# A change to a kernel

A Trainium2 kernel in raw Bass. Each change is traced through the code before it is run; then its result is given, and at the end why.

## The inputs

From the reference program:

~~~python
kernel_name = 'mk_decoder_preln_d2_seqx_r4_6996e3'
~~~

The reference program's inputs, by name, type and shape:

~~~text
x: float32 [32, 128, 256]
ctx_1024: float32 [32, 128, 256]
fside_BxS2_0: float32 [32, 128]
L0_attn_Wq: float32 [256, 256]
L0_attn_bq: float32 [256]
L0_attn_Wk: float32 [256, 256]
L0_attn_bk: float32 [256]
L0_attn_Wv: float32 [256, 256]
L0_attn_bv: float32 [256]
L0_attn_Wo: float32 [256, 256]
L0_attn_bo: float32 [256]
L0_attn_scale: float32 [1]
L0_xattn_Wq_w: float32 [256, 256]
L0_xattn_Wq_b: float32 [256]
L0_xattn_Wk_w: float32 [256, 256]
L0_xattn_Wk_b: float32 [256]
L0_xattn_Wv_w: float32 [256, 256]
L0_xattn_Wv_b: float32 [256]
L0_ffn_router_w: float32 [256, 8]
L0_ffn_router_b: float32 [8]
L0_ffn_expert_w: float32 [8, 256, 256]
L0_ffn_expert_b: float32 [8, 256]
L1_attn_W_qkv: float32 [256, 768]
L1_attn_W_out: float32 [256, 256]
L1_xattn_Wq: float32 [256, 256]
L1_xattn_Wkv: float32 [256, 512]
L1_xattn_Wo: float32 [256, 256]
L1_xattn_q_norm_w: float32 [16]
L1_xattn_k_norm_w: float32 [16]
L1_ffn_clip_x: float32 [1]
L1_ffn_clip_down: float32 [1]
L1_ffn_w_gate: float32 [704, 256]
L1_ffn_w_up: float32 [704, 256]
L1_ffn_w_down: float32 [256, 704]
~~~

## The kernel

This version passes the check below. Parts that the changes do not touch are left out, as marked.

~~~python
import numpy as np
import concourse.bass as bass
from concourse import mybir
from contextlib import ExitStack
F32 = mybir.dt.float32
BF16 = mybir.dt.bfloat16
F32R = mybir.dt.float32r
U32 = mybir.dt.uint32
I32 = mybir.dt.int32
ALU = mybir.AluOpType
ACT = mybir.ActivationFunctionType
AX = mybir.AxisListType
B, S, D = 32, 128, 256
P = 128
KC = D // P
H, HD = 16, 16
# ... lines 17 to 31 left out
ROW_BUFS = 8
# ... lines 33 to 35 left out
def waits(eng, sem, value):
    if isinstance(value, int) and value <= 0:
        return
    eng.wait_ge(sem, value)
# ... lines 40 to 58 left out
def seq(x, b):
    if isinstance(b, int):
        return x[:, b, :]
    return x[:, bass.ds(b, 1), :].rearrange("p a d -> p (a d)")
# ... lines 63 to 66 left out
class Norm:
    def __init__(self, ctx, nc, name, sem):
        self.stats = ctx.enter_context(nc.sbuf_tensor(f"{name}_stats", [P, 2, 6], F32))
        self.mean_var = ctx.enter_context(nc.sbuf_tensor(f"{name}_mean_var", [P, 2, 2], F32))
        self.var_eps = ctx.enter_context(nc.sbuf_tensor(f"{name}_var_eps", [P, 2, 1], F32))
        self.rstd = ctx.enter_context(nc.sbuf_tensor(f"{name}_rstd", [P, 2, 1], F32))
        self.mean_done = sem("mean_done")
        self.eps_added = sem("eps_added")
        self.rstd_done = sem("rstd_done")
def norm_statistics(dve, n, k, x, b, par, waited=False):
    if not waited:
        waits(dve, n.rstd_done, b - 1)
    dve.bn_stats(n.stats[:, par, :], seq(x, b))
    dve.drain()
    dve.bn_aggr(n.mean_var[:, par, :], n.stats[:, par, :]).then_inc(n.mean_done, 1)
def norm_rstd(pool, n, k, b, par):
    pool.wait_ge(n.mean_done, b + 1)
    pool.tensor_tensor(n.var_eps[:, par, :], n.mean_var[:, par, 1:2], k.eps[:, 0:1], ALU.add).then_inc(n.eps_added, 1)
    pool.wait_ge(n.eps_added, b + 1)
    pool.tensor_tensor(n.rstd[:, par, :], n.var_eps[:, par, :], k.minus_half[:, 0:1],
                       ALU.pow).then_inc(n.rstd_done, 1)
def heads_attention(nc, name, x, k, w_in, w_out, qkv_bias=None, out_bias=None, mask=None, mask_from=(0, 0),
                    keep=None, mask_by_dve=False, rope=None, batch_rope=None, ctx_t=None, scale=1.0,
                    loads=(), x_arrives={}, pool_after=None, fold=None, fill=None,
                    gathered=None, fetch=None):
    XN, PR, QK, SC, PV = 1, 2, 3, 4, 5
    with ExitStack() as ctx:
        sems, held = [], ExitStack()
        def sb(n, shape, dt=F32):
            return ctx.enter_context(nc.sbuf_tensor(f"{name}_{n}", shape, dt))
        def bank(n):
            return ctx.enter_context(nc.psum_tensor(f"{name}_{n}", [P, 512], F32))
        def sem(n):
            sems.append(held.enter_context(nc.semaphore(f"{name}_{n}")))
            return sems[-1]
        split = isinstance(w_in, tuple)
        rotated = rope is not None or batch_rope is not None
        late = batch_rope is not None
# ... lines 105 to 110 stand in the diff
        if x_split:
            xn_low = sb("xn_low", [P, 2, KC, S], F32R)
            xn_low_done = sem("xn_low_done")
        if ctx_t is not None:
# ... lines 115 to 120 left out
        if rotated:
            qk = sb("qk", [P, 2 * D])
            by_cos = sb("by_cos", [P, 2 * D])
            by_sin = sb("by_sin", [P, 2 * D])
            qk_rot = sb("qk_rot", [P, 2 * D])
        if late:
            squares = sb("squares", [P, 2 * D])
# ... lines 128 to 135 stand in the diff
            row_added = sem("row_added")
        q_t = sb("q_t", [P, 2, KC, S])
        k_t = sb("k_t", [P, 2, 2, KC, S])
        v = sb("v", [P, 4, H, 2 * HD])
# ... lines 140 to 144 left out
        share = sb("share", [P, H])
# ... lines 146 to 152 left out
        vm_bank, qk_bank, turn_bank, o_bank = map(bank, ("vm_bank", "qk_bank", "turn_bank", "o_bank"))
        v_p, neg_max_p = vm_bank[:, 0:D], vm_bank[:, D:D + S]
        xn_tp = (vm_bank if late else turn_bank)[:, 0:D]
        o_tp, out_p = o_bank[:, 0:D], o_bank[:, D:2 * D]
        o_rows = o_bank[:].rearrange("p (h d) -> p h d", d=2 * HD)
        (v_ready, xn_done, xn_tp_done, xn_t_done, qk_p_done, v_p_done, v_done, qk_done, cos_done,
         sin_done, rot_done, qkt_p_done, qk_t_done, scores_done, max_done, high_done, parts_done,
         max_p_done, max_t_done, shifted, exp_done, zeroed, pv_done, o_wide_done, o_rows_done,
         share_done, o_n_done, o_tp_done, o_t_done, out_p_done, x_biased, x_done) = map(sem, (
             "v_ready", "xn_done", "xn_tp_done", "xn_t_done", "qk_p_done", "v_p_done", "v_done",
# ... lines 163 to 168 left out
        def upto(n):
            return min(n, B) if isinstance(n, int) else n
        if ctx_t is None:
            @block.sync
            def _(sp):
                clear_former(sp, k)
                if fetch is not None:
                    fetch(sp)
                if fill is not None:
# ... lines 178 to 183 left out
        else:
            @block.sync
            def _(sp):
                def load(b, par):
                    waits(sp, c_low_done if split else v_p_done, b - 1)
                    src = ctx_t[b] if isinstance(b, int) else \
                        ctx_t[bass.ds(b, 1)].rearrange("a d t -> (a d) t")
# ... lines 191 to 199 left out
        def _(pe):
            for s, n in loads:
                pe.wait_ge(s, n)
            def turn_x(b, par):
                pe.wait_ge(xn_done, b + 1)
                if late:
# ... lines 206 to 215 left out
                last.then_inc(xn_tp_done, 1)
            def project_qk(b, par):
                pe.wait_ge(xn_t_done, b + 1)
                waits(pe, qk_t_done if not rotated else squared if late else qk_done, b)
# ... lines 220 to 325 left out
            def weighted_values(b, vbuf):
                pe.wait_ge(exp_done if mask is None else zeroed, 4 * b + 4)
# ... lines 328 to 372 left out
            def body(t, phase, live):
                if live(SC):
                    scores(t - SC, (phase - SC) % 2)
                if live(PV):
                    weighted_values(t - PV, (phase - PV) % 4)
                if live(XN):
                    turn_x(t - XN, (phase - XN) % 2)
                if live(PR):
                    project_qk(t - PR, (phase - PR) % 2)
                if live(PV):
                    turn_o(t - PV)
                if live(QK) and late:
                    turn_qk(t - QK)
                if live(SC):
                    turn_max(t - SC)
                    scores_turned(t - SC, (phase - SC) % 2)
# ... lines 389 to 391 left out
                if live(PR):
                    project_v(t - PR, (phase - PR) % 2)
                if live(PV):
                    project_out(t - PV)
                if live(PR) and rotated and not late:
                    turn_qk(t - PR)
                if fold is not None and isinstance(t, int) and t == B + 2:
# ... lines 399 to 401 left out
        def _(dve):
# ... lines 403 to 415 left out
            def max_parts(b):
# ... lines 417 to 420 left out
                dve.tensor_tensor(neg_max_parts[:, :, 4:8], neg_max[:],
                                  neg_max_parts[:, :, 0:4].bitcast(F32), ALU.subtract
# ... lines 423 to 428 left out
            def by_cosines(b, tab):
                dve.wait_ge(qk_done, b + 1)
                waits(dve, rot_done, b)
                cos = tab[:, 0:2 * HD].rearrange("p (a d) -> p a d", a=2)
                dve.tensor_tensor(by_cos[:].rearrange("p (a h d) -> p a h d", a=2, h=H),
# ... lines 434 to 439 stand in the diff
                    dve.memset(neg_max_parts[:].bitcast(F32), 0.0)
# ... lines 441 to 467 stand in the diff
                if live(QK) and late:
                    b = t - QK
                    dve.wait_ge(rms_done, b + 1)
                    dve.wait_ge(turned, b + 1)
                    waits(dve, qkt_p_done, b)
                    dve.tensor_tensor(qk_rot[:].rearrange("p (h d) -> p h d", d=HD),
                                      by_cos[:].rearrange("p (h d) -> p h d", d=HD),
                                      rms[:, :, None].broadcast_to([P, 2 * H, HD]),
                                      ALU.mult).then_inc(rot_done, 1)
# ... lines 477 to 479 left out
                if live(PR) and rotated and not late:
                    b = t - PR
# ... lines 482 to 485 left out
                if live(PR) and late:
                    b = t - PR
                    dve.wait_ge(squared, b + 1)
                    waits(dve, rms_done, b)
# ... lines 490 to 492 left out
                    dve.tensor_tensor(mean_sq[:], sum_sq[:], k.rms_eps[:], ALU.add).then_inc(rms_eps, 1)
                if live(PV):
                    b = t - PV
                    dve.wait_ge(o_rows_done, b + 1)
                    dve.reciprocal(share[:], o_rows[:, :, HD]).then_inc(share_done, 1)
                    dve.wait_ge(share_done, b + 1)
                    waits(dve, o_tp_done, b)
# ... lines 500 to 505 stand in the diff
                    by_cosines(t - PR, seq(batch_rope, t - PR))
                if live(XN) and x_split:
                    b = t - XN
                    dve.wait_ge(xn_t_done, b + 1)
                    waits(dve, v_p_done, b - 1)
                    dve.tensor_tensor(xn_low[:, xp, :, :].rearrange("p c t -> p (c t)"), xn_tp,
                                      xn_t[:, xp, :, :].rearrange("p c t -> p (c t)").bitcast(F32),
                                      ALU.subtract).then_inc(xn_low_done, 1)
                if live(XN) and split and late:
                    b = t - XN
                    dve.wait_ge(c_high_done, b + 1)
                    waits(dve, v_p_done, b - 1)
                    dve.tensor_tensor(c_low[:, xp, :, :].rearrange("p c t -> p (c t)"),
                                      c_t[:, xp, :, :].rearrange("p c t -> p (c t)"),
                                      c_high[:, xp, :, :].rearrange("p c t -> p (c t)").bitcast(F32),
                                      ALU.subtract).then_inc(c_low_done, 1)
                if live(PV) and turn_by_dve:
# ... lines 523 to 526 left out
                if live(PR) and rotated:
                    b = t - PR
                    dve.wait_ge(sin_done, b + 1)
                    dve.wait_ge(cos_done, b + 1)
                    if not late:
                        waits(dve, qkt_p_done, b)
# ... lines 533 to 538 stand in the diff
                    waits(dve, pv_done, 4 * b - 12)
                    if isinstance(t, int) and t == PR:
                        dve.wait_ge(v_ready, 2)
                    dve.tensor_tensor(v[:, (phase - PR) % 4, :, 0:HD],
# ... lines 543 to 545 left out
                if live(SC) and keep is not None:
                    zero_hidden(t - SC, 0)
                    zero_hidden(t - SC, 1)
                if live(PV):
                    b = t - PV
                    dve.wait_ge(out_p_done, b + 1)
                    if out_bias is not None:
                        dve.wait_ge(x_biased, b + 1)
                    dve.tensor_tensor(seq(x, b), out_p, seq(x, b), ALU.add).then_inc(x_done, 1)
                if live(SC) and keep is not None:
# ... lines 556 to 559 left out
        def _(act):
            def exps(b, g):
                act.wait_ge(shifted, 4 * b + g + 1)
                waits(act, pv_done, 4 * b)
                act.activation(probs_t[:, g, :, :].rearrange("p j s -> p (j s)"), score_banks[g][:],
                               ACT.Exp).then_inc(exp_done, 1)
            def copy_qk_t(b, par):
                src = turn_bank if rotated else qk_bank
                act.wait_ge(qkt_p_done if rotated else qk_p_done, b + 1)
                waits(act, shifted, 4 * b - 4)
                act.activation(q_t[:, par, :, :].rearrange("p c t -> p (c t)"), src[:, 0:2 * S],
                               ACT.Copy, scale=scale)
                for half, kept in enumerate((k.even_rows, k.odd_rows)):
                    last = act.activation(k_t[:, par, half, :, :].rearrange("p c t -> p (c t)"),
                                          src[:, 2 * S:4 * S], ACT.Copy, scale=kept[:, 0:1])
                last.then_inc(qk_t_done, 1)
            def body(t, phase, live):
                xp = (phase - XN) % 2
                if live(QK) and not late:
                    copy_qk_t(t - QK, (phase - QK) % 2)
                if live(XN) and ctx_t is not None and split:
                    b = t - XN
# ... lines 582 to 591 left out
                if live(XN):
                    b = t - XN
                    act.wait_ge(xn_tp_done, b + 1)
# ... lines 595 to 597 left out
                if live(PR) and late:
                    b = t - PR
# ... lines 600 to 604 left out
                    act.activation(squares[:], qk_bank[:], ACT.Square).then_inc(squared, 1)
                if live(SC):
# ... lines 607 to 609 left out
                    for j, kept in enumerate((k.even_parts, k.odd_parts)):
                        last = act.activation(neg_max_t[:, j, :], neg_max_p, ACT.Copy, scale=kept)
                    last.then_inc(max_t_done, 1)
                if live(QK) and late:
                    copy_qk_t(t - QK, (phase - QK) % 2)
                if live(SC):
                    exps(t - SC, 0)
                if live(PV) and not turn_by_dve:
                    b = t - PV
                    act.wait_ge(o_tp_done, b + 1)
                    waits(act, out_p_done, b)
                    act.activation(o_t[:].rearrange("p c t -> p (c t)"), o_tp,
                                   ACT.Copy).then_inc(o_t_done, 1)
# ... lines 623 to 628 stand in the diff
                        act.wait_ge(v_ready, 2)
                    act.wait_ge(v_p_done, b + 1)
                    waits(act, pv_done, 4 * b - 12)
                    act.activation(v[:, (phase - PR) % 4, :, 0:HD],
                                   v_p.rearrange("p (h d) -> p h d", d=HD), ACT.Copy).then_inc(v_done, 1)
                if fold is not None and isinstance(t, int) and t == B + 2:
                    act.wait_ge(fold.product_done, 1)
                    act.activation(fold.w_qk[:].rearrange("p c n -> p (c n)"), qk_bank[:], ACT.Copy)
# ... lines 637 to 642 stand in the diff
            def gather(b):
                waits(pool, row_added, b - 3)
                pool.indirect_dma_start(row_in[:, b % 4, :], None, rows_out,
# ... lines 646 to 655 stand in the diff
                    pool.tensor_tensor(seq(x, b), seq(x, b), out_bias[:], ALU.add
                                       ).then_inc(x_biased, 1)
                if live(PR) and rotated:
                    b = t - PR
                    pool.wait_ge(qk_done, b + 1)
                    waits(pool, turned if late else rot_done, b)
                    tab = rope if not late else seq(batch_rope, b)
                    sin = tab[:, 2 * HD:4 * HD].rearrange("p (a f d) -> p a f d", a=2, f=2)
                    dst = by_sin[:].rearrange("p (a h f d) -> p a h f d", a=2, h=H, f=2)
                    src = qk[:].rearrange("p (a h f d) -> p a h f d", a=2, h=H, f=2)
                    for f in range(2):
                        last = pool.tensor_tensor(dst[:, :, :, f, :], src[:, :, :, 1 - f, :],
                                                  sin[:, :, f, :][:, :, None, :].broadcast_to(
                                                      [P, 2, H, HD // 2]), ALU.mult)
                    last.then_inc(sin_done, 1)
                if live(SC) and by_position:
                    b = t - SC
                    for g in range(HG):
                        pool.wait_ge(exp_done, 4 * b + g + 1)
                        pool.tensor_tensor(arrived[:, g:g + 1], k.eps[:, 0:1], k.eps[:, 0:1], ALU.add)
                        pool.affine_select(probs_t[:, g, :, :], probs_t[:, g, :, :], [[0, 4], [1, S]],
                                           ALU.is_ge, 0.0, base=0, channel_multiplier=-1
# ... lines 678 to 694 stand in the diff
                pool_after(pool)
        blocks.close()
        hand_on(k, sems, held)
def context_attention(nc, name, x, k, w_qk, row_weights, columns, w_v, v_bias, ctx_t, loads,
                      pool_after=None):
    with ExitStack() as ctx:
        sems, held = [], ExitStack()
        def sb(n, shape, dt=F32):
            return ctx.enter_context(nc.sbuf_tensor(f"{name}_{n}", shape, dt))
        def bank(n):
            return ctx.enter_context(nc.psum_tensor(f"{name}_{n}", [P, 512], F32))
# ... lines 706 to 708 left out
        norm = Norm(ctx, nc, name, sem)
        by_weights = sb("by_weights", [P, D])
        row_sum = sb("row_sum", [P, 2, 1])
        xn = sb("xn", [P, 2, D])
# ... lines 713 to 723 left out
        xn_bank, q_bank, v_bank, score_bank, pt_bank, out_bank = map(
# ... lines 725 to 727 left out
        (xn_done, xn_tp_done, xn_t_done, q_p_done, row_sum_done, row_done, v_p_done, v_done, q_t_done,
         scores_done, max_done, shift_done, exp_done, share_done, pt_p_done, pt_done, out_p_done,
         x_done) = map(
             sem, ("xn_done", "xn_tp_done", "xn_t_done", "q_p_done", "row_sum_done", "row_done",
# ... lines 732 to 736 left out
        def _(sp):
            def load(b, buf):
                waits(sp, scores_done, b - 3)
                src = ctx_t[b] if isinstance(b, int) else \
                    ctx_t[bass.ds(b, 1)].rearrange("a d t -> (a d) t")
                sp.dma_start(c_t[:, buf, :, :], src.rearrange("(c p) t -> p c t", p=P)
                             ).then_inc(c_loaded[buf], 16)
# ... lines 744 to 750 left out
        def _(pe):
            for s, n in loads:
                pe.wait_ge(s, n)
            def body(t, phase, live):
                par, other = phase % 2, 1 - phase % 2
                if live(1):
                    b = t - 1
                    pe.wait_ge(xn_done, b + 1)
                    waits(pe, xn_t_done, b)
                    for c in range(KC):
                        last = pe.transpose(xn_tp[:, c * S:(c + 1) * S],
                                            xn[:, other, c * P:(c + 1) * P], k.ident[:])
                    last.then_inc(xn_tp_done, 1)
# ... lines 764 to 777 left out
                if live(1):
# ... lines 779 to 787 left out
                    buf = (phase - 1) % 4
                    pe.wait_ge(c_loaded[buf], 4 * (b - buf) + 16)
# ... lines 790 to 803 left out
        def _(dve):
            norm_statistics(dve, norm, k, x, 0, 0)
            def body(t, phase, live):
# ... lines 807 to 818 left out
                if live(0):
                    dve.wait_ge(norm.rstd_done, t + 1)
                    waits(dve, xn_tp_done, t - 1)
                    dve.tensor_scalar(xn[:, par, :], seq(x, t), norm.mean_var[:, par, 0:1],
                                      norm.rstd[:, par, :], ALU.subtract, ALU.mult
                                      ).then_inc(xn_done, 1)
# ... lines 825 to 839 left out
                if live(0):
                    dve.wait_ge(xn_done, t + 1)
# ... lines 842 to 846 left out
                if live(2):
                    b = t - 2
                    dve.wait_ge(exp_done, b + 1)
                    dve.reciprocal(share[:, (phase - 2) % 4, :], total[:, par, :]).then_inc(share_done, 1)
# ... lines 851 to 856 left out
                if live(3):
# ... lines 858 to 860 left out
                    dve.scalar_tensor_tensor(seq(x, b), out_bank[:, 0:D], share[:, (phase - 3) % 4, :],
                                             seq(x, b), ALU.mult, ALU.add).then_inc(x_done, 1)
            pipeline(dve, body, 4, 4)
        @block.scalar
        def _(act):
            def body(t, phase, live):
                par, other = phase % 2, 1 - phase % 2
                if live(1):
                    b = t - 1
                    act.wait_ge(xn_tp_done, b + 1)
# ... lines 871 to 881 left out
                if live(1):
# ... lines 883 to 885 left out
                    for f in range(KC):
                        last = act.activation(q_t[:, other, f, :], q_p[:, f * S:(f + 1) * S],
                                              ACT.Identity, bias=columns[:, f:f + 1],
                                              scale=D ** -0.5)
# ... lines 890 to 902 left out
def experts(nc, name, x, k, w_router, router_bias, w_experts, expert_bias, rows_in, rows_out,
            zero_filled, scattered, y_stored, slots, gates, loads, pool_after=None, act_first=None):
    with ExitStack() as ctx:
        sems, held = [], ExitStack()
        def sb(n, shape, dt=F32):
            return ctx.enter_context(nc.sbuf_tensor(f"{name}_{n}", shape, dt))
        def bank(n):
            return ctx.enter_context(nc.psum_tensor(f"{name}_{n}", [P, 512], F32))
# ... lines 911 to 914 left out
        mean_var = sb("mean_var", [P, 4, 2])
        var_eps = sb("var_eps", [P, 4, 1])
        rstd = sb("rstd", [P, 4, 1])
        xn = sb("xn", [P, ROW_BUFS, D])
# ... lines 919 to 928 left out
        before = sb("before", [P, 2, E], BF16)
# ... lines 930 to 954 left out
        (mean_done, eps_added, rstd_done, xn_done, xn_tp_done, xn_t_done, logits_p_done, logits_done,
# ... lines 956 to 958 left out
         out_done, y_done) = map(sem, (
# ... lines 960 to 982 left out
        def _(pe):
            for s, n in loads:
                pe.wait_ge(s, n)
            for t in periods:
                b = t - 1
                if 0 <= b < B:
                    pe.wait_ge(xn_done, b + 1)
# ... lines 990 to 993 left out
                    last.then_inc(xn_tp_done, 1)
# ... lines 995 to 1041 left out
        def _(dve):
            def statistics(b):
                waits(dve, rstd_done, (b - 4) // 2 + 1)
                dve.bn_stats(stats[:, b % 2, :], x[:, b, :])
            def mean_and_variance(b):
                dve.drain()
                dve.bn_aggr(mean_var[:, b % 4, :], stats[:, b % 2, :]).then_inc(mean_done, 1)
# ... lines 1049 to 1056 left out
            for t in periods:
# ... lines 1058 to 1062 left out
                if t < B:
                    dve.wait_ge(rstd_done, t // 2 + 1)
                    waits(dve, xn_tp_done, t - ROW_BUFS + 1)
                    if t >= ROW_BUFS:
                        dve.wait_ge(scattered[t % ROW_BUFS], 16 * (t // ROW_BUFS))
                    dve.tensor_scalar(xn[:, t % ROW_BUFS, :], x[:, t, :], mean_var[:, t % 4, 0:1],
                                      rstd[:, t % 4, :], ALU.subtract, ALU.mult
                                      ).then_inc(xn_done, 1)
# ... lines 1071 to 1086 left out
                if t + 3 < B:
                    waits(dve, xn_done, t)
# ... lines 1089 to 1139 left out
            dve.tensor_tensor(bias_parts[32:64, :], bias_rows[32:64, :],
                              bias_parts[32:64, :].bitcast(F32), ALU.subtract).then_inc(bias_done, 1)
# ... lines 1142 to 1150 left out
            for i in range(TILES + 1):
                if i < TILES:
                    dve.wait_ge(high_done, i + 1)
                    waits(dve, out_done, i - 1)
                    dve.tensor_tensor(xt_low[:, i % 2, :, :].rearrange("p c t -> p (c t)"),
                                      turn_banks[i % 2][:, 0:D],
                                      xt_high[:, i % 2, :, :].rearrange("p c t -> p (c t)").bitcast(F32),
                                      ALU.subtract).then_inc(low_done, 1)
# ... lines 1159 to 1161 left out
        def _(act):
            if act_first is not None:
                act_first(act)
            for b in range(B):
                act.wait_ge(xn_tp_done, b + 1)
# ... lines 1167 to 1172 left out
            act.activation(powers[:].rearrange("p b e -> p (b e)"),
                           logits[:].rearrange("p b e -> p (b e)"), ACT.Exp).then_inc(exp_done, 1)
# ... lines 1175 to 1188 left out
        def _(pool):
            def pair_rstd(j):
                pair = slice(2 * j % 4, 2 * j % 4 + 2)
                pool.wait_ge(mean_done, 2 * j + 2)
                waits(pool, xn_done, 2 * j - 2)
# ... lines 1194 to 1197 left out
                pool.tensor_tensor(rstd[:, pair, :], var_eps[:, pair, :],
                                   k.minus_half[:, 0:2, None], ALU.pow).then_inc(rstd_done, 1)
            pair_rstd(0)
            pool.wait_ge(zero_filled, 16 * FILLS)
            for t in periods:
# ... lines 1203 to 1205 left out
                if 0 <= b < B:
                    pool.wait_ge(slot_done, b + 1)
                    pool.indirect_dma_start(
                        rows_in, bass.IndirectOffsetOnAxis(ap=slots_in[:, b:b + 1], axis=0),
                        xn[:, b % ROW_BUFS, :], None).then_inc(scattered[b % ROW_BUFS], 16)
# ... lines 1211 to 1222 left out
def quantised_ffn(nc, name, x, k, w_gate, w_up, w_down, clips, out, loads):
    with ExitStack() as ctx:
        def sb(n, shape, dt=F32, c=ctx):
            return c.enter_context(nc.sbuf_tensor(f"{name}_{n}", shape, dt))
        def bank(n, c, dt=F32):
            return c.enter_context(nc.psum_tensor(f"{name}_{n}", [P, 2048 // (4 if dt == F32 else 2)], dt))
        def sem(n):
            return ctx.enter_context(nc.semaphore(f"{name}_{n}"))
# ... lines 1231 to 1261 left out
        with ExitStack() as part:
            norm = Norm(part, nc, name, sem)
# ... lines 1264 to 1268 left out
            scale = dict(gate=gate_scale, up=up_scale, down=down_scale)
# ... lines 1270 to 1317 left out
            def _(act):
                act.activation(exps[:], clips[:], ACT.Exp, scale=-1.0).then_inc(sig_exp, 1)
                for number, n in enumerate(names):
                    act.wait_ge(inverted, number + 1)
                    for c in range(shapes[n][1]):
                        last = act.activation(raw[n][:, c, :], raw[n][:, c, :], ACT.Copy, bias=ROUND,
                                              scale=inverse[n][:, c:c + 1])
# ... lines 1325 to 1348 left out
            def _(dve):
# ... lines 1350 to 1355 left out
                def body(t, par, live):
                    if live(0):
                        norm_statistics(dve, norm, k, x, t, par)
                    if live(1):
                        b = t - 1
                        dve.wait_ge(norm.rstd_done, b + 1)
                        dve.tensor_scalar(seq(flat, b), seq(x, b), norm.mean_var[:, 1 - par, 0:1],
                                          norm.rstd[:, 1 - par, :], ALU.subtract, ALU.mult
                                          ).then_inc(xn_done, 1)
                    if live(2):
                        b = t - 2
                        dve.wait_ge(xn_done, b + 1)
# ... lines 1368 to 1374 left out
                for number, n in enumerate(names):
# ... lines 1376 to 1380 left out
                    dve.reciprocal(inverse[n][:], scale[n][:]).then_inc(inverted, 1)
                for c in range(KC):
                    dve.tensor_scalar(diagonal[:, c, :], k.ident[:], down_scale[:, c:c + 1], None,
                                      ALU.mult).then_inc(diag_done, 1)
# ... lines 1385 to 1405 left out
        with ExitStack() as part:
# ... lines 1407 to 1451 left out
            def _(act):
                def body(t, par, live):
# ... lines 1454 to 1473 left out
                    if live(0):
                        act.activation(unit(xn_all, t), unit(xn_all, t), ACT.Copy, bias=ROUND,
                                       scale=act_inverse[:, 0:1]).then_inc(scaled, 1)
# ... lines 1477 to 1490 left out
            def _(dve):
                dve.memset(hidden_max[:], 0.0).then_inc(zeroed, 1)
                dve.wait_ge(zeroed, 1)
                def body(t, par, live):
# ... lines 1495 to 1499 left out
                    if live(3):
                        u = t - 3
                        for i in range(IC):
# ... lines 1503 to 1513 left out
                            dve.scalar_tensor_tensor(dst, up_banks[i % 3][0:r, :],
                                                     up_scale[0:r, i:i + 1], silu[0:r, i % 3, :],
                                                     ALU.mult, ALU.mult).then_inc(hidden_done, 1)
# ... lines 1517 to 1527 left out
                dve.tensor_scalar(act_scale[:, 1:2], max_bank[:, P:P + 1], sig[:, 1:2], 1.0 / QMAX,
                                  ALU.mult, ALU.mult).then_inc(sc, 1)
# ... lines 1530 to 1534 left out
        with ExitStack() as part:
# ... lines 1536 to 1538 left out
            h_scaled, h_clipped, h_ints_done, down_done, addend_done, x_done = map(sem, (
# ... lines 1540 to 1549 left out
            def _(dve):
                def body(t, par, live):
                    if live(0):
                        for r, lo, hi in parts:
                            h = hidden_part(t, r, lo, hi)
                            dve.tensor_scalar(h, h, act_inverse[0:r, 1:2], ROUND,
                                              ALU.mult, ALU.add).then_inc(h_scaled, 1)
# ... lines 1557 to 1562 left out
                    if live(1):
                        u = t - 1
                        for s in range(U):
# ... lines 1566 to 1568 left out
                            dve.tensor_tensor(addend[:, s, :], out_banks[s][:, 0:D], down_row[:],
                                              ALU.mult).then_inc(addend_done, 1)
# ... lines 1571 to 1596 left out
            def _(pool):
                def body(t, par, live):
                    for s in range(U):
                        n = U * t + s
                        pool.wait_ge(addend_done, n + 1)
                        pool.tensor_tensor(seq(x, n), seq(x, n), addend[:, s, :], ALU.add
# ... lines 1603 to 1616 left out
def decoder(nc, a, out):
    with ExitStack() as ctx:
        def sb(n, shape, dt=F32, c=ctx):
            return c.enter_context(nc.sbuf_tensor(n, shape, dt))
        def sem(n):
            return ctx.enter_context(nc.semaphore(n))
# ... lines 1623 to 1635 left out
            table[n] for n in ("ident", "even_rows", "odd_rows", "iota", "even_parts", "odd_parts"))
        k.earlier, k.region, k.region_start, k.upto, k.tile_no = (
            table[n] for n in ("earlier", "region", "region_start", "upto", "tile_no"))
        k.ident_bf = sb("ident_bf", [P, P], BF16)
# ... lines 1640 to 1645 stand in the diff
        x_loaded = [sem("x_loaded0"), sem("x_loaded1")]
        k.constants_done = sem("constants_done")
        with ExitStack() as early:
            def big(n, shape, dt=F32):
# ... lines 1650 to 1673 left out
            row_loaded = [sem(f"row_loaded{i}") for i in range(4)]
            slots = big("slots", [P, B], U32)
            gates = big("gates", [P, B])
            rows_in = nc.dram_tensor("rows_in", (ROWS, D), F32, kind="Internal").ap()
            rows_out = nc.dram_tensor("rows_out", (TILES * S, D), F32, kind="Internal").ap()
# ... lines 1679 to 1692 left out
            def halve(pool, n, chunks):
                pool.wait_ge(loaded[n][0], 16)
                for c in chunks:
                    pool.tensor_copy(high[n][:, c, :], weights[n][:, c, :]).then_inc(halved[n], 1)
                    pool.wait_ge(halved[n], 2 * c + 1)
                    pool.tensor_tensor(low[n][:, c, :], weights[n][:, c, :],
                                       high[n][:, c, :].bitcast(F32), ALU.subtract
# ... lines 1700 to 1709 left out
            def rope_angles(pool):
                sine, cosine, turns, part = (rope_parts[i] for i in (7, 3, 0, 1))
                step(pool, pool.tensor_tensor(sine, pos[:, :, None].broadcast_to([P, B, HD // 2]),
                                              table["freq"][:, None, :].broadcast_to([P, B, HD // 2]),
                                              ALU.mult))
                step(pool, pool.tensor_scalar(turns, sine, 1.0 / TWO_PI, ROUND, ALU.mult, ALU.add))
                step(pool, pool.tensor_scalar(turns, turns, -ROUND, None, ALU.add))
                for part_of in PI_PARTS:
                    step(pool, pool.tensor_scalar(part, turns, -part_of, None, ALU.mult))
# ... lines 1719 to 1721 left out
                step(pool, pool.tensor_scalar(turns, cosine, 1.0 / TWO_PI, ROUND, ALU.mult, ALU.add))
                step(pool, pool.tensor_scalar(turns, turns, -ROUND, -TWO_PI, ALU.add, ALU.mult))
# ... lines 1724 to 1729 left out
            def rope_table(pool):
                half = HD // 2
                pool.wait_ge(sines_done, 2)
                step(pool, pool.tensor_scalar(rope_parts[6], rope_parts[7], -1.0, None, ALU.mult))
                step(pool, pool.tensor_scalar(norm_w[:, 1, :], norm_w[:, 1, :], HD ** 0.5, None, ALU.mult))
                for to, source in ((0, 3), (1, 3), (2, 3), (3, 3), (4, 6), (5, 7), (6, 6), (7, 7)):
                    which, f = to % 4 // 2, (to if to < 4 else 1 - to) % 2
                    w = norm_w[:, which, f * half:(f + 1) * half]
                    step(pool, pool.tensor_tensor(rope_parts[to], rope_parts[source],
                                                  w[:, None, :].broadcast_to([P, B, half]), ALU.mult))
# ... lines 1740 to 1745 left out
            with ExitStack() as part:
                scale = sb("l0_scale", [P, 1], F32, part)
# ... lines 1748 to 1751 left out
                smalls = [(tables[:], a["tables"]), (scale[:], spread(a["L0_scale"], 1)),
# ... lines 1753 to 1778 left out
                        act.dma_start(dst, src).then_inc(small[i], 16)
                @block.vector
                def _(dve):
                    dve.memset(k.ones[:], 1.0)
                    dve.memset(zeros[:], 0.0)
                    dve.memset(k.minus_half[:], -0.5)
                    dve.memset(k.eps[:], EPS)
                    dve.memset(k.rms_eps[:], HD * RMS_EPS)
                    for s in small[0:2]:
                        dve.wait_ge(s, 16)
                    dve.tensor_copy(k.ident_bf[:], k.ident[:])
                    dve.tensor_copy(k.pick[:], table["pick"][:, :, None].broadcast_to([P, 2, S]))
                    dve.tensor_copy(causal[:], table["causal"].rearrange("p (a s) -> p a s", a=2))
                    dve.tensor_copy(window[:], table["window"].rearrange("p (a s) -> p a s", a=2))
                    for lo in (0, 2 * HD):
                        dve.tensor_scalar(l0_rope[:, lo:lo + HD], l0_rope[:, lo:lo + HD], scale[:],
                                          None, ALU.mult)
                    for s in small[2:] + row_loads:
                        dve.wait_ge(s, 16)
                    dve.tensor_tensor(fold.products[:], l0_xattn_bq[:], l0_xattn_bk[:], ALU.mult
# ... lines 1799 to 1815 left out
            experts(nc, "l0f", x, k, w["L0_router"], rows_of["L0_router_b"], (high["L0_experts"], low["L0_experts"]),
                    a["L0_expert_b"], rows_in, rows_out, zero_filled, scattered, y_stored, slots, gates,
                    [loaded["L0_router"], (halved["L0_experts"], 2 * KC)],
                    pool_after=lambda pool: halve(pool, "L1_xattn_w_in", range(KC)), act_first=rope_waves)
            heads_attention(nc, "l1a", x, k, w["L1_attn_w_in"], w["L1_attn_w_out"], mask=window, keep=table["keep"],
                            gathered=(rows_out, y_stored, row_loaded, slots, gates),
                            scale=HD ** -0.5, loads=[loaded["L1_attn_w_in"], loaded["L1_attn_w_out"]],
# ... lines 1823 to 1850 left out
def kernel(**inputs):
# ... lines 1852 to 1856 left out
    order = _np.arange(D).reshape(H, HD // 2, 2).transpose(0, 2, 1).reshape(D)
# ... lines 1858 to 1892 left out
~~~

## The check

Each version is built for the chip and then run in the instruction-level simulator with its race detector on. The run must end, and the outputs must be finite and agree with the reference within bounds. A version can fail by a data race, a semaphore race, a deadlock, NaN or inf, wrong values, a read of memory that it has not written, or a refusal by the build. The simulator fills memory that was never written with NaN and refuses most reads of bytes that still belong to an earlier tile.

## Change 1, to the kernel above

~~~diff
--- before.py
+++ after.py
@@ -105,6 +105,7 @@
         x_split = split and not late
         turn_by_dve = qkv_bias is None
         by_position = mask is not None and keep is None
+        ahead = turn_by_dve
         norm = Norm(ctx, nc, name, sem)
         xn = sb("xn", [P, 2, D])
         xn_t = sb("xn_t", [P, 2, KC, S], F32R if x_split else F32)
@@ -128,8 +129,13 @@
             sum_sq = sb("sum_sq", [P, 2 * H])
             mean_sq = sb("mean_sq", [P, 2 * H])
             rms = sb("rms", [P, 2 * H])
+            log_sq = sb("log_sq", [P, 2 * H])
+            root = sb("root", [P, 2 * H])
+            half_root_sq = sb("half_root_sq", [P, 2 * H])
             squared, summed, rms_eps, rms_done, turned = map(
                 sem, ("squared", "summed", "rms_eps", "rms_done", "turned"))
+            logged, rooted, root_squared, error_done, factor_done = map(
+                sem, ("logged", "rooted", "root_squared", "error_done", "factor_done"))
         if gathered is not None:
             rows_out, y_stored, row_loaded, slots, gates = gathered
             row_in = sb("row_in", [P, 4, D])
@@ -434,6 +440,29 @@
                                   qk[:].rearrange("p (a h d) -> p a h d", a=2, h=H),
                                   cos[:, :, None, :].broadcast_to([P, 2, H, HD]),
                                   ALU.mult).then_inc(cos_done, 1)
+            def add_row(b, buf):
+                dve.wait_ge(row_loaded[buf], 4 * (b - buf) + 16)
+                gate = gates[:, b:b + 1] if isinstance(b, int) else gates[:, bass.ds(b, 1)]
+                dve.scalar_tensor_tensor(seq(x, b), row_in[:, buf, :], gate, seq(x, b),
+                                         ALU.mult, ALU.add).then_inc(row_added, 1)
+            def next_norm(t, phase, live):
+                par = phase % 2
+                if live(-1) and gathered is not None:
+                    add_row(t + 1, (phase + 1) % 4)
+                    dve.wait_ge(row_added, t + 2)
+                if live(0):
+                    dve.wait_ge(norm.rstd_done, t + 1)
+                    waits(dve, xn_tp_done, t - 1)
+                    dve.tensor_scalar(xn[:, par, :], seq(x, t), norm.mean_var[:, par, 0:1],
+                                      norm.rstd[:, par, :], ALU.subtract, ALU.mult
+                                      ).then_inc(xn_done, 1)
+                if live(-1):
+                    norm_statistics(dve, norm, k, x, t + 1, 1 - par, waited=gathered is not None)
+            if gathered is not None:
+                add_row(0, 0)
+                dve.wait_ge(row_added, 1)
+            if ahead:
+                norm_statistics(dve, norm, k, x, 0, 0)
             def body(t, phase, live):
                 par, xp = phase % 2, (phase - XN) % 2
                 if isinstance(t, int) and t == 0:
@@ -441,27 +470,18 @@
                     dve.memset(v[:], 0.0).then_inc(v_ready, 1)
                     dve.wait_ge(v_ready, 1)
                     dve.memset(v[:, :, :, HD:HD + 1], 1.0).then_inc(v_ready, 1)
-                if live(0) and gathered is not None:
-                    buf = phase % 4
-                    dve.wait_ge(row_loaded[buf], 4 * (t - buf) + 16)
-                    gate = gates[:, t:t + 1] if isinstance(t, int) else gates[:, bass.ds(t, 1)]
-                    dve.scalar_tensor_tensor(seq(x, t), row_in[:, buf, :], gate, seq(x, t),
-                                             ALU.mult, ALU.add).then_inc(row_added, 1)
-                    dve.wait_ge(row_added, t + 1)
-                    waits(dve, xn_done, t - 1)
-                if live(XN):
+                if not ahead and live(XN):
                     b = t - XN
                     dve.wait_ge(norm.rstd_done, b + 1)
                     waits(dve, xn_tp_done, b - 1)
                     dve.tensor_scalar(xn[:, xp, :], seq(x, b), norm.mean_var[:, xp, 0:1],
                                       norm.rstd[:, xp, :], ALU.subtract, ALU.mult
                                       ).then_inc(xn_done, 1)
-                if live(0):
+                if not ahead and live(0):
                     if isinstance(t, int) and t in x_arrives:
                         dve.wait_ge(x_arrives[t], 16)
-                    if gathered is None:
-                        waits(dve, xn_done, t - 1)
-                    norm_statistics(dve, norm, k, x, t, par, waited=gathered is not None)
+                    waits(dve, xn_done, t - 1)
+                    norm_statistics(dve, norm, k, x, t, par)
                 if live(SC):
                     for g in range(HG - 1):
                         head_max(t - SC, g)
@@ -500,6 +520,8 @@
                     dve.tensor_tensor(o_n[:].rearrange("p (h d) -> p h d", d=HD), o_rows[:, :, 0:HD],
                                       share[:, :, None].broadcast_to([P, H, HD]), ALU.mult
                                       ).then_inc(o_n_done, 1)
+                if not rotated:
+                    next_norm(t, phase, live)
                 if live(PR) and rotated and not late:
                     by_cosines(t - PR, rope)
                 if live(PR) and late:
@@ -533,6 +555,8 @@
                         dve.tensor_tensor(qk_rot[:], by_cos[:], by_sin[:], ALU.add).then_inc(rot_done, 1)
                     else:
                         dve.tensor_tensor(by_cos[:], by_cos[:], by_sin[:], ALU.add).then_inc(turned, 1)
+                if late:
+                    next_norm(t, phase, live)
                 if live(PR) and qkv_bias is not None:
                     b = t - PR
                     dve.wait_ge(v_p_done, b + 1)
@@ -623,6 +647,17 @@
                 if live(SC):
                     for g in range(1, HG):
                         exps(t - SC, g)
+                if live(PR) and late:
+                    b = t - PR
+                    act.wait_ge(rms_eps, b + 1)
+                    waits(act, rooted, b)
+                    act.activation(log_sq[:], mean_sq[:], ACT.Ln).then_inc(logged, 1)
+                    act.wait_ge(logged, b + 1)
+                    waits(act, rms_done, b)
+                    act.activation(root[:], log_sq[:], ACT.Exp, scale=-0.5).then_inc(rooted, 1)
+                    act.wait_ge(rooted, b + 1)
+                    act.activation(half_root_sq[:], root[:], ACT.Square, scale=0.5 ** 0.5
+                                   ).then_inc(root_squared, 1)
                 if live(PR) and qkv_bias is None:
                     b = t - PR
                     if isinstance(t, int) and t == PR:
@@ -637,6 +672,8 @@
                     act.activation(fold.row_weights[:], turn_bank[:, 0:D], ACT.Copy, scale=D ** -0.5)
                     act.activation(fold.columns[:], turn_bank[:, D:D + KC + 1], ACT.Copy,
                                    scale=D ** -0.5).then_inc(fold.folded, 1)
+            if late:
+                act.preload_act_table_set("natural_log_exp_and_others")
             pipeline(act, body, PV + 1, 4)
         @block.gpsimd
         def _(pool):
@@ -646,10 +683,12 @@
                                         bass.IndirectOffsetOnAxis(ap=slots[:, b:b + 1], axis=0)
                                         ).then_inc(row_loaded[b % 4], 16)
             def body(t, phase, live):
+                if live(-1) and not rotated:
+                    norm_rstd(pool, norm, k, t + 1, (phase + 1) % 2)
+                if live(0) and not ahead:
+                    norm_rstd(pool, norm, k, t, phase % 2)
                 if gathered is not None and t + 4 < B:
                     gather(t + 4)
-                if live(0):
-                    norm_rstd(pool, norm, k, t, phase % 2)
                 if live(XN) and out_bias is not None:
                     b = t - XN
                     pool.wait_ge(xn_done, b + 1)
@@ -678,17 +717,31 @@
                                            ).then_inc(zeroed, 1)
                 if live(PR) and late:
                     b = t - PR
-                    pool.wait_ge(rms_eps, b + 1)
+                    pool.wait_ge(root_squared, b + 1)
+                    waits(pool, factor_done, b)
+                    pool.tensor_tensor(half_root_sq[:], mean_sq[:], half_root_sq[:], ALU.mult
+                                       ).then_inc(error_done, 1)
+                    pool.wait_ge(error_done, b + 1)
+                    waits(pool, rms_done, b)
+                    pool.tensor_tensor(half_root_sq[:], k.three_halves[:], half_root_sq[:], ALU.subtract
+                                       ).then_inc(factor_done, 1)
+                    pool.wait_ge(factor_done, b + 1)
                     waits(pool, rot_done, b)
-                    pool.tensor_tensor(rms[:], mean_sq[:], k.minus_half[:, 0:2 * H],
-                                       ALU.pow).then_inc(rms_done, 1)
+                    pool.tensor_tensor(rms[:], root[:], half_root_sq[:], ALU.mult).then_inc(rms_done, 1)
+                if live(-1) and late:
+                    norm_rstd(pool, norm, k, t + 1, (phase + 1) % 2)
             if gathered is None:
+                if ahead:
+                    norm_rstd(pool, norm, k, 0, 0)
                 pipeline(pool, body, PV + 1, 4)
             else:
                 for i in range(4):
                     pool.wait_ge(y_stored[i], 16 * len(range(i, TILES, 4)))
-                for b in range(4):
-                    gather(b)
+                gather(0)
+                gather(1)
+                norm_rstd(pool, norm, k, 0, 0)
+                gather(2)
+                gather(3)
                 for t in range(B + PV):
                     body(t, t % 4, lambda s, t=t: 0 <= t - s < B)
             if pool_after is not None:
@@ -1640,6 +1693,7 @@
         k.pick = sb("pick", [P, 2, S], F32R)
         k.ones = sb("ones", [P, P])
         k.minus_half = sb("minus_half", [P, 2 * H])
+        k.three_halves = sb("three_halves", [P, 2 * H])
         k.eps = sb("eps", [P, 1])
         k.rms_eps = sb("rms_eps", [P, 2 * H])
         clips = sb("clips", [P, 2])
~~~

### Trace

1. The hunks in order.
 - 105: new flag `ahead = turn_by_dve`.
 - 128: SBUF `log_sq`, `root`, `half_root_sq` `[P, 2*H]` F32, and semaphores `logged`, `rooted`, `root_squared`, `error_done`, `factor_done`.
 - 434: Vector helpers `add_row` and `next_norm`, with prologue calls for row 0 (`row_in`, `gates`, `x`, `xn`, `norm.*`).
 - 441: the old row add, normalise and statistics go or are gated by `not ahead`.
 - 500 and 533: `next_norm` called mid-body (`not rotated`) or late in the body (`late`).
 - 623: Scalar Ln, Exp, Square over `mean_sq`, `log_sq`, `root`.
 - 637: activation table preload.
 - 646: `norm_rstd` moved ahead by one row on GpSimd.
 - 678: three GpSimd operations replace the pow. Prologue order of gathers altered.
 - 1640: `k.three_halves` `[P, 2*H]` allocated.

2. Does the one-row lead deadlock in the late case? At body t, DVE `next_norm` waits `norm.rstd_done >= t+1`. GpSimd raises it at the end of body t-1, in `norm_rstd(..., t, ...)`, which waits `mean_done >= t+1`. DVE raises that at the end of its body t-1. For t=0, the prologue `norm_statistics(..., 0, 0)` gives mean_done 1 and the GpSimd prologue gives rstd_done 1. At t=31 `live(-1)` should be false. The body of `pipeline` is left out, but context_attention also starts with `norm_statistics(dve, norm, k, x, 0, 0)` before its pipeline, so a one-row lead is already in use there. No cycle is seen.

3. Does the non-rotated, gathered order hang? GpSimd issues gather(0), gather(1), then `norm_rstd(0)`. DVE `add_row(0, 0)` waits row_loaded[0] >= 16, which gather(0) supplies. At body 0, GpSimd `norm_rstd(1)` needs mean_done 2. DVE reaches it after row 1 (row_loaded[1] >= 16), already issued. `gather(4)` then waits row_added >= 1, which the prologue supplied, and that is exactly the reader of buffer 0. At t=10, `gather(14)` waits row_added >= 11, so row 10 has left buffer 2. At t=27, `gather(31)` waits 28, and buffer 3 held row 27. Ordered.

4. Removed waits: `waits(dve, xn_done, t - 1)` goes on the ahead paths. Can the statistics of row t+1 overwrite a live `mean_var` slot? Slot 1-par was read by the normalise of row t-1 on the same engine, one body earlier. `norm_statistics` puts `dve.drain()` before `bn_aggr`, so that earlier read is finished. GpSimd's read of the slot is covered by `waits(dve, n.rstd_done, b - 1)`, which for b=t+1 asks for t, the count after row t-1. `xn[:, par]` last held row t-2, and `waits(dve, xn_tp_done, t - 1)` means row t-2 has been turned. These close.

5. The flags: do any calls fall between cases? A non-rotated call with a qkv bias would normalise twice, and a rotated non-late call without one never. The printed l1a call is cut off and the other calls are left out. The printed lines do not show such a combination.

6. The late reciprocal root. Scalar: `act.wait_ge(rms_eps, b + 1)`, Ln to `log_sq`, wait `logged`, Exp with scale -0.5 to `root`, wait `rooted`, Square with scale sqrt(0.5) to `half_root_sq`, raising `root_squared`. First trip b=0 counts are 1 each. At b=1, `waits(act, rms_done, 1)` holds the writes of `root` and `half_root_sq` until GpSimd's last read of both. `log_sq` is guarded by `rooted >= 1`. The next `mean_sq` write comes after `waits(dve, rms_done, b)`, behind GpSimd's read of it. Ln and Exp share `natural_log_exp_and_others`, by the Trainium skill, page "ScalarE: Activation LUTs". The algebra is root * (1.5 - 0.5 * mean_sq * root^2), a Newton step. It requires a buffer filled with 1.5.

7. GpSimd then waits `root_squared >= b+1`, multiplies `half_root_sq` by `mean_sq`, waits `error_done`, and runs `pool.tensor_tensor(half_root_sq[:], k.three_halves[:], half_root_sq[:], ALU.subtract)`. All operands are SBUF, which this engine may access. Semaphore order holds, since each step waits for the previous one. DVE's rotation at QK = 3 waits `rms_done` for b = t-3, produced one body earlier at PR = 2, so there is no cycle.

8. Who writes `k.three_halves`? The last hunk only adds `k.three_halves = sb("three_halves", [P, 2 * H])`. The constants block shown is contiguous: `dve.memset(k.ones[:], 1.0)`, `zeros`, `k.minus_half` with -0.5, `k.eps` with EPS, `k.rms_eps` with HD * RMS_EPS, then the waits on `small`. No memset for `three_halves` appears among them, and the diff adds none anywhere. Could a left-out line write it? Left-out lines are unchanged from a version in which that name did not exist, so none can name it. It is a separate allocation in decoder scope, so a memset of a neighbour does not cover it.

9. Follow it: at the first late trip, t = 2, b = 0, GpSimd reads 32 columns of `k.three_halves` on 128 partitions, all never written. The fill is NaN. If not stopped there, the subtract writes NaN to `half_root_sq`, then to `rms`, then `qk_rot` and the scores. A late call exists in the design, since `rope_angles` builds per-row angles for `batch_rope`. The call itself is among the left-out lines.

10. Remaining: five more semaphores and a few hundred bytes per partition are small growth. `preload_act_table_set` cannot be judged from the printed lines. The certain fault on every schedule is the unwritten constant at step 8. It should be met as a read of memory never written, with NaN as its symptom if the read itself goes through. No race or deadlock found ranks before it.

Verdict before the run: it reads memory that it has not written, or goes out of bounds (chance of passing: 4 in 100).

### Result

The version read memory that it had not written, or went out of bounds.

~~~text
RuntimeError: Attempt to read data for sbuf tensor three_halves (id: 12) accessed memory that's uninitialized
~~~

## Trying a fix

Step 8 of the trace already found this fault: the message's tensor `three_halves` (id 12) is the allocation that the last hunk adds, and no memset fills it. The constants block must write 1.5 there, before its closing signal.

~~~diff
--- before.py
+++ after.py
@@ -1837,4 +1837,5 @@
                     dve.memset(zeros[:], 0.0)
                     dve.memset(k.minus_half[:], -0.5)
+                    dve.memset(k.three_halves[:], 1.5)
                     dve.memset(k.eps[:], EPS)
                     dve.memset(k.rms_eps[:], HD * RMS_EPS)
~~~

The memset covers all 128 partitions and 32 columns on the engine that already fills `k.minus_half`, in the same setup block, so GpSimd's later subtract reads 1.5 behind the same ordering. It adds no space and changes no count. The remaining risk is a second fault that the first one hid, such as a race on the shared `half_root_sq` or in the reordered norm; the trace found none, so passing is likely. Chance of passing: 85 in 100.

The patched version passed the check.

The run confirms that filling `three_halves` clears the fault, and the whole patched version passed; it was not run on a chip. The patch cures the fault, gives up no overlap and keeps every part of the change. "before its closing signal" rests on left-out lines: no printed line shows that block's signal.

## Why change 1 failed

The deciding rule, from the message and the check's statement, is that a version can fail by a read of memory that it has not written, as GpSimd's subtract reads `three_halves` here. Before the change, the late `ALU.pow` took its constant from `k.minus_half`, which the constants block fills with -0.5.

A chip would be harmed too (not run). Leftover bytes in place of 1.5 would scale `rms`, and with it `qk_rot`, wrongly. The code's arithmetic settles that.

The trace in hindsight. The trace's verdict was right. Step 8 decided it, by matching the new allocation against the contiguous memsets and ruling out the left-out lines; step 9 placed the first read at t = 2, b = 0.

Step 4 gave a false reason for the gathered path: there `next_norm` passes `waited=gathered is not None`, so `norm_statistics` skips `waits(dve, n.rstd_done, b - 1)`. GpSimd's read of the slot is covered instead by `dve.wait_ge(norm.rstd_done, t + 1)` earlier in the same `next_norm`, so the step's conclusion stands.

Step 5 (the flag combinations), step 10 (the preload) and step 2's `pipeline` body rested on left-out lines. The patched version keeps that code and differs from the failing one by one memset, so these doubts close for this check only. Step 9's existence of a late call also rested on left-out lines; the message confirms that the buffer is read. The runs showed no second fault.

To carry over. When a change adds a constant buffer and an instruction that reads it, look for the line that fills it under that name before the first read; the allocation beside other constants fills nothing.
